# A change to a kernel

A Trainium2 kernel in Tile. Each change is traced through the code before it is run; then its result is given, and at the end why.

## The inputs

From the reference program:

~~~python
kernel_name = 'mk_xattn_seq_d4_seqx_r8_bc9e06'
~~~

The reference program's inputs, by name, type and shape:

~~~text
x: float32 [32, 64, 256]
ctx_2048: float32 [32, 64, 256]
mask_1x1xSxS2_fc1: float32 [1, 1, 64, 64]
mask_Bx1xSxS2_ff1: float32 [32, 1, 64, 64]
L0_xattn_w_qk: float32 [64, 64]
L0_xattn_w_v: float32 [64, 64]
L0_xattn_b_v: float32 [64]
L0_xattn_w_t: float32 [64, 64]
L0_xattn_b_t: float32 [64]
L1_xattn_ln1_s: float32 [256]
L1_xattn_ln1_b: float32 [256]
L1_xattn_w_qkv: float32 [256, 768]
L1_xattn_b_qkv: float32 [768]
L1_xattn_w_ao: float32 [256, 256]
L1_xattn_b_ao: float32 [256]
L1_xattn_ln2_s: float32 [256]
L1_xattn_ln2_b: float32 [256]
L1_xattn_w_q: float32 [256, 256]
L1_xattn_b_q: float32 [256]
L1_xattn_w_kv: float32 [256, 512]
L1_xattn_b_kv: float32 [512]
L1_xattn_w_co: float32 [256, 256]
L1_xattn_b_co: float32 [256]
L1_xattn_ln3_s: float32 [256]
L1_xattn_ln3_b: float32 [256]
L1_xattn_w1: float32 [256, 1024]
L1_xattn_b1: float32 [1024]
L1_xattn_w2: float32 [1024, 256]
L1_xattn_b2: float32 [256]
L2_xattn_ln1_s: float32 [256]
L2_xattn_ln1_b: float32 [256]
L2_xattn_w_qkv: float32 [256, 768]
L2_xattn_b_qkv: float32 [768]
L2_xattn_w_ao: float32 [256, 256]
L2_xattn_b_ao: float32 [256]
L2_xattn_ln2_s: float32 [256]
L2_xattn_ln2_b: float32 [256]
L2_xattn_w_q: float32 [256, 256]
L2_xattn_b_q: float32 [256]
L2_xattn_w_kv: float32 [256, 512]
L2_xattn_b_kv: float32 [512]
L2_xattn_w_co: float32 [256, 256]
L2_xattn_b_co: float32 [256]
L2_xattn_ln3_s: float32 [256]
L2_xattn_ln3_b: float32 [256]
L2_xattn_w1: float32 [256, 1024]
L2_xattn_b1: float32 [1024]
L2_xattn_w2: float32 [1024, 256]
L2_xattn_b2: float32 [256]
L3_xattn_ln1_w: float32 [256]
L3_xattn_ln1_b: float32 [256]
L3_xattn_ln2_w: float32 [256]
L3_xattn_ln2_b: float32 [256]
L3_xattn_maa_x: float32 [256]
L3_xattn_maa_w1: float32 [256, 160]
L3_xattn_maa_w2: float32 [5, 32, 256]
L3_xattn_maa_stack: float32 [5, 256]
L3_xattn_time_decay: float32 [256]
L3_xattn_decay_w1: float32 [256, 64]
L3_xattn_decay_w2: float32 [64, 256]
L3_xattn_faaaa: float32 [32, 8]
L3_xattn_Wr: float32 [256, 256]
L3_xattn_Wk: float32 [256, 256]
L3_xattn_Wv: float32 [256, 256]
L3_xattn_Wg: float32 [256, 256]
L3_xattn_Wo: float32 [256, 256]
L3_xattn_gn_w: float32 [256]
L3_xattn_gn_b: float32 [256]
L3_xattn_ffn_maa_k: float32 [256]
L3_xattn_ffn_maa_r: float32 [256]
L3_xattn_ffn_Wk: float32 [256, 256]
L3_xattn_ffn_Wr: float32 [256, 256]
L3_xattn_ffn_Wv: float32 [256, 256]
~~~

## The kernel

This version passes the check below. Parts that the changes do not touch are left out, as marked.

~~~python
from contextlib import ExitStack
import concourse.bass as bass
import concourse.tile as tile
from concourse import mybir
from concourse.masks import make_identity
from concourse._compat import with_exitstack
PARAMS = (-7.0,-0.2,-4.0,-0.9,0.0,1.0,1.3,6.8,0.4,0.5,1.5,0.8,0.6,1.0,0.4,1.5,1.4,1.1,0.5,0.7,0.7)
(
    L0_AT0, L0_AT1, L0_LOAD, PROJ, CPROJ, PROJ_D, CORE_D, MLP, MLP_S, MLP_D, GAP, MLP_LOAD,
    LEAD, SLOT, START, R1_D, R2, R2_D, F0, F1, F1_D,
) = PARAMS
L0_AT = (L0_AT0, L0_AT1)
FP = mybir.dt.float32
FPR = mybir.dt.float32r
AF = mybir.ActivationFunctionType
ALU = mybir.AluOpType
AX = mybir.AxisListType
B, S, E = 32, 64, 256
T = B * S
P = 128
NG = 4
NT = T // P // NG
GB = B // NG
GR = T // NG
NH, HD = 16, 16
FF = 4 * E
RH, RS = 32, 8
XM = 32
LN_EPS = 1e-5
_VEC_SIZES = [("L0_b_t", 1)]
for _l in ("L1", "L2"):
    _VEC_SIZES += [
        (f"{_l}_{n}", c)
        for n, c in [
            ("ln1_s", 2), ("ln1_b", 2), ("ln2_s", 2), ("ln2_b", 2), ("ln3_s", 2), ("ln3_b", 2),
            ("b_q1", 2), ("b_k1", 2), ("b_v1", 2), ("b_q2", 2), ("b_k2", 2), ("b_v2", 2), ("b1", 8),
        ]
    ]
_VEC_SIZES += [
    (f"L3_{n}", 2)
    for n in (
        "ln1_w", "ln1_b", "ln2_w", "ln2_b", "maa_x", "gn_w", "gn_b", "ffn_maa_k", "ffn_maa_r",
        "time_decay", "faaaa",
    )
] + [("L3_maa_stack", 10)]
VEC = {}
_at = 0
for _n, _c in _VEC_SIZES:
    VEC[_n] = _at
    _at += _c
NVEC = _at
ROWS = ["L1_b_ao", "L1_b_co", "L1_b2", "L2_b_ao", "L2_b_co", "L2_b2", "L0_b_v"]
ROW = {n: i for i, n in enumerate(ROWS)}
W3 = {n: i for i, n in enumerate(["Wk", "Wv", "Wr", "Wg", "Wo", "ffn_Wk", "ffn_Wr", "ffn_Wv"])}
def timed(pieces, t0, t1):
    total, at, out = sum(c for c, _ in pieces) or 1.0, 0.0, []
    for c, piece in pieces:
        out.append((t0 + (t1 - t0) * (at + c / 2) / total, piece))
        at += c
    return out
def emit(*timed_lists):
    for _, piece in sorted((p for ps in timed_lists for p in ps), key=lambda p: p[0]):
        piece()
@with_exitstack
def tile_xattn_stack(ctx: ExitStack, tc: tile.TileContext, a: dict, out: bass.AP):
    nc = tc.nc
    PSUM = bass.MemoryType.PSUM
    const = ctx.enter_context(tc.tile_pool(name="const", bufs=1))
    small = ctx.enter_context(tc.tile_pool(name="small", bufs=4))
    psum = ctx.enter_context(tc.tile_pool(name="psum", bufs=2, space=PSUM))
    dram = ctx.enter_context(tc.tile_pool(name="dram", bufs=2, space=bass.MemoryType.DRAM))
    work = ctx.enter_context(tc.tile_pool(name="work", bufs=2))
    XN, LNT = 2, 4
    BUFS = {"mm": 2, "sc": 2, "tp": 2, "pc": 1, "pd": 1}
    def bank(name, tag="mm"):
        return psum.tile([P, 512], FP, tag=tag, name=name, bufs=BUFS[tag])
# ... lines 77 to 79 left out
    xg = [const.tile([P, NT, E], FP, name=f"x{g}") for g in range(NG)]
    vecs = const.tile([P, NVEC], FP, name="vecs")
    nc.scalar.dma_start(vecs, a["vecs"])
    ident = const.tile([P, P], FP, name="ident")
    make_identity(nc, ident)
    half = const.tile([P, 8], FP, name="half")
    nc.vector.memset(half, -0.5)
    tiny = const.tile([P, 3], FP, name="tiny")
    nc.vector.memset(tiny[:, 0:1], 1e-7)
    nc.vector.memset(tiny[:, 1:2], LN_EPS)
    nc.vector.memset(tiny[:, 2:3], 0.0)
    def vec(name, i=0):
        c = VEC[name] + i
        return vecs[:, c : c + 1]
    def row(name):
        r = const.tile([P, E], FP, tag="row", name=name, bufs=3)
        nc.scalar.dma_start(r, a["rows"][ROW[name]].partition_broadcast(P))
        return r
    def by_batch(ap):
        return ap.rearrange("p (b t) -> p b t", b=GB)
    def layernorm_T(stage, g, u, tag, evac, then=None, btag="mm", xtag="xn", pool=work, bufs=None, step=None):
        assert at_stage[g, u] == stage
        js = range(2 * u, 2 * u + 2)
        stats = small.tile([P, 2, 6], FP, tag="stats", name=f"stats_{tag}_{u}")
        mv = small.tile([P, 2, 2], FP, tag="mv", name=f"mv_{tag}_{u}")
        for i, j in enumerate(js):
            nc.vector.bn_stats(stats[:, i, :], xg[g][:, j, :])
            nc.vector.bn_aggr(mv[:, i, :], stats[:, i, :])
        rstd = small.tile([P, 2], FP, tag="rstd", name=f"rstd_{tag}_{u}")
        nc.gpsimd.tensor_scalar(rstd, mv[:, :, 1], 1.0, LN_EPS, ALU.mult, ALU.add)
        nc.gpsimd.tensor_tensor(rstd, rstd, half[:, :2], ALU.pow)
        nmr = small.tile([P, 2], FP, tag="nmr", name=f"nmr_{tag}_{u}")
        nc.vector.scalar_tensor_tensor(nmr, mv[:, :, 0], -1.0, rstd, ALU.mult, ALU.mult)
        xn = pool.tile([P, 2, E], FP, tag=xtag, name=f"xn_{tag}_{u}", bufs=bufs or XN)
        for i, j in enumerate(js):
            nc.scalar.activation(
                xn[:, i, :], xg[g][:, j, :], AF.Identity, bias=nmr[:, i : i + 1], scale=rstd[:, i : i + 1]
            )
        if then:
            then()
        ps = bank(f"pln_{tag}_{u}", btag).rearrange("p (c t) -> p c t", c=2)
        for c in range(2):
            for i in range(2):
                nc.tensor.transpose(ps[:, c, i * P : (i + 1) * P], xn[:, i, c * P : (c + 1) * P], ident)
        evac(ps)
        if step:
            matrix, evac_step = step
            ps = bank(f"pst_{tag}_{u}", btag).rearrange("p (c t) -> p c t", c=2)
            for c in range(2):
                for i in range(2):
                    nc.tensor.matmul(
                        ps[:, c, i * P : (i + 1) * P], xn[:, i, c * P : (c + 1) * P], matrix,
                        start=True, stop=True,
                    )
            evac_step(ps)
    def split(hi, lo, src):
        nc.scalar.copy(hi, src)
        nc.vector.tensor_tensor(lo, src, hi, ALU.subtract)
    def product(ps, terms):
        n = 3 * len(terms)
        for i, (sta, mov) in enumerate(terms):
            for k, (x, y) in enumerate(((0, 0), (0, 1), (1, 0))):
                at = 3 * i + k
                nc.tensor.matmul(ps, sta[x], mov[y], start=(at == 0), stop=(at == n - 1))
    def project_T(ps, w, cols, src):
        for c in range(2):
            nc.tensor.matmul(ps, w[:, c, cols], src[:, c, :], start=(c == 0), stop=(c == 1))
    at_stage = {}
    def add_to_x(g, u, ps):
        xs = xg[g][:, 2 * u : 2 * u + 2, :]
        nc.vector.tensor_tensor(xs, xs, ps, ALU.add)
        at_stage[g, u] += 1
    def add_row(g, u, r):
        xs = xg[g][:, 2 * u : 2 * u + 2, :]
        nc.gpsimd.tensor_tensor(xs, xs, r.unsqueeze(1).broadcast_to([P, 2, E]), ALU.add)
    def ring(pool, name, shape, n, fill):
        tiles = [pool.tile(shape, FP, name=f"{name}{i}", bufs=1) for i in range(n)]
        for t in tiles:
            fill(t)
        turn, busy = [0], [False] * n
        def take():
            turn[0] += 1
            i = turn[0] % n
            assert not busy[i], name
            busy[i] = True
            def done():
                busy[i] = False
            return tiles[i], done
        return take
    def layer0(pool):
        st = {}
        def weights():
            bd = st["bd"] = pool.tile([P, 4, P], FP, tag="ctxT", name="bd", bufs=1)
            nc.vector.memset(bd, 0.0)
            for h in range(2):
                nc.scalar.dma_start(
                    bd[h * S : (h + 1) * S, :3, h * S : (h + 1) * S], a["l0w"].rearrange("w c o -> c w o")
                )
            ps = bank("pww")
            nc.tensor.matmul(ps[:, :P], bd[:, 0, :], bd[:, 0, :], start=True, stop=True)
            nc.vector.tensor_copy(bd[:, 3, :], ps[:, :P])
            st["bv"] = row("L0_b_v")
        def load(g):
            yg = st[g] = work.tile([P, NT, E], FP, tag="lnT", name=f"y{g}", bufs=LNT)
            for u in range(2):
                js = slice(2 * u, 2 * u + 2)
                nc.sync.dma_start(yg[:, js], y_rows[g][:, js])
                nc.sync.dma_start(xg[g][:, js], x_rows[g][:, js])
        def project(g, u):
            if u == 1 and g + 1 < NG:
                load(g + 1)
            kx = pool.tile([P, 2, E], FP, tag="qT", name=f"kx_{g}_{u}")
            ps = bank(f"pqk_{g}_{u}")
            nc.tensor.matmul(ps, st["bd"][:, 3, :], xg[g][:, 2 * u : 2 * u + 2, :], start=True, stop=True)
            nc.scalar.copy(kx, ps.rearrange("p (j n) -> p j n", j=2))
            st[g, u] = kx, pool.tile([P, 2, E], FP, tag="cT", name=f"d_{g}_{u}", bufs=4)
        def energy(g, j):
            u, v = j // 2, j % 2
            kx, _ = st[g, u]
            rs = small.tile([P, 2, 2], FP, tag="rs", name=f"rs_{g}_{j}")
            nmx = small.tile([P, 2, 2], FP, tag="nmx", name=f"nmx_{g}_{j}")
            att = pool.tile([P, 4, E], FP, tag="s", name=f"att_{g}_{j}", bufs=3)
# ... lines 202 to 220 left out
            xvT = pool.tile([P, 2, 2, S], FP, tag="cn", name=f"xvT_{g}_{j}", bufs=3)
# ... lines 222 to 225 left out
            ri = small.tile([P, 2, 2], FP, tag="ri", name=f"ri_{g}_{j}")
# ... lines 227 to 231 left out
        def values(g, j):
# ... lines 233 to 247 left out
            den = pool.tile([P, E], FP, tag="cn", name=f"den_{g}_{j}", bufs=3)
# ... lines 249 to 252 left out
        def finish(g, u):
            ps = bank(f"pt_{g}_{u}")
            nc.tensor.matmul(ps, st["bd"][:, 2, :], st[g, u][1], start=True, stop=True)
            r = pool.tile([P, 2, E], FP, tag="kT", name=f"r_{g}_{u}", bufs=1)
            nc.scalar.activation(r, ps.rearrange("p (j n) -> p j n", j=2), AF.Relu, bias=vec("L0_b_t"))
            xs = xg[g][:, 2 * u : 2 * u + 2, :]
            nc.gpsimd.tensor_tensor(xs, xs, r, ALU.add)
            at_stage[g, u] = 0
# ... lines 261 to 275 left out
    def attention(stage, key, g, pool, ctx_of, w, mask_of):
        tag = f"{key}{g}"
        st = {"kbd": {}, "vts": {}}
        def start():
            st["hi"] = work.tile([P, 2, GR], FPR, tag="lnT", bufs=LNT, name=f"hi_{tag}")
            st["lo"] = work.tile([P, 2, GR], FPR, tag="lnT", bufs=LNT, name=f"lo_{tag}")
            st["src"] = st["hi"], st["lo"]
            if ctx_of:
                raw = ctx_of(tag)
                hi = work.tile([P, 2, GR], FPR, tag="lnT", bufs=LNT, name=f"chi_{tag}")
                lo = pool.tile([P, 2, GR], FPR, tag="ctxT", name=f"clo_{tag}", bufs=1)
# ... lines 287 to 291 left out
            st["qT"] = pool.tile([P, 2, GR], FP, tag="qT", name=f"qT_{tag}")
            st["kT"] = pool.tile([P, 2, GR], FP, tag="kT", name=f"kT_{tag}", bufs=1)
        def norm(u):
            us = slice(2 * u * P, (2 * u + 2) * P)
            layernorm_T(
                stage, g, u, tag, lambda ps: split(st["hi"][:, :, us], st["lo"][:, :, us], ps),
                lambda: add_row(g, u, w()["row"]),
            )
        def project(ps, col, src):
            wx = w()["x"]
            product(ps, [
                ([wx[:, i, c, col : col + P] for i in range(2)], [src[i][:, c, :] for i in range(2)])
                for c in range(2)
            ])
        def keys(o):
            ps = bank(f"pk_{tag}_{o}")
            project(ps, E + o * P, st["src"])
            nc.scalar.activation(st["kT"][:, o, :], ps, AF.Identity, bias=w()["b"][:, 2 + o : 3 + o])
        def spread(hg):
            st["kbd", hg], st["kdone", hg] = env["kbds"]()
            for h in range(8):
                hs = slice(h * HD, (h + 1) * HD)
                nc.sync.dma_start(
                    st["kbd", hg][hs, :, h % 4, :], st["kT"][hs, :, hg * 2 * P : (hg + 1) * 2 * P]
                )
        def queries(o):
            ps = bank(f"pq_{tag}_{o}")
            project(ps, o * P, (st["hi"], st["lo"]))
            nc.scalar.activation(
                st["qT"][:, o, :], ps, AF.Identity, bias=w()["b"][:, o : o + 1], scale=0.25
            )
        def vals(hg):
            vts, st["vdone", hg] = env["vbds"]()
            st["vts", hg] = vts
# ... lines 326 to 341 left out
        def scores(j):
            kbd, toff = st["kbd", j // 2], (j % 2) * P
            m, n = st["mask"]
            s = st["s", j] = pool.tile([P, 2, NH // 2, S], FP, tag="s", name=f"s_{tag}_{j}", bufs=3)
# ... lines 346 to 359 left out
            mx = small.tile([P, NH], FP, tag="mx", name=f"mx_{tag}_{j}")
# ... lines 361 to 374 left out
        def turn(j, q):
            if q == 0:
                st["pT", j] = pool.tile([P, 8, P], FP, tag="pT", name=f"pT_{tag}_{j}")
            pT = st["pT", j]
            ps = bank(f"ppT_{tag}_{j}_{q}", "tp")
            for i in range(4):
                nc.tensor.transpose(
                    ps[:, i * P : (i + 1) * P],
                    st["s", j][:, q, 2 * i : 2 * i + 2, :].rearrange("p h k -> p (h k)"), ident,
                )
            nc.scalar.activation(pT[:, 4 * q : 4 * q + 4, :].rearrange("p i k -> p (i k)"), ps, AF.Exp)
        def heads(j):
# ... lines 387 to 399 left out
            ri = small.tile([P, NH], FP, tag="ris", name=f"ris_{tag}_{j}")
            nc.vector.reciprocal(ri, pcv[:, :, 16])
            cn = st["cn", j] = pool.tile([P, NH, HD], FP, tag="cn", name=f"cn_{tag}_{j}", bufs=3)
# ... lines 403 to 405 left out
        def turn_back(j):
            ps = bank(f"pcT_{tag}_{j}", "pd")
            for c in range(2):
                nc.tensor.transpose(
                    ps[:, c * P : (c + 1) * P],
                    st["cn", j][:, 8 * c : 8 * c + 8, :].rearrange("p h d -> p (h d)"), ident,
                )
            ct = st["cT", j] = pool.tile([P, 2, 2, P], FPR, tag="cT", name=f"cT_{tag}_{j}", bufs=4)
            split(ct[:, 0], ct[:, 1], ps[:, :E].rearrange("p (c k) -> p c k", c=2))
        def out(j):
            u, v = j // 2, j % 2
            if v == 0:
                st["po"] = bank(f"po_{tag}_{u}").rearrange("p (j n) -> p j n", j=2)
            ct, wo = st["cT", j], w()["o"]
            product(st["po"][:, v], [
                ([ct[:, k, c] for k in range(2)], [wo[:, k, c] for k in range(2)]) for c in range(2)
            ])
            if v == 1:
                add_to_x(g, u, st["po"])
# ... lines 425 to 427 left out
        vs = [(1.3, lambda h=h: vals(h)) for h in range(2)]
        sp = [(0.0, lambda h=h: spread(h)) for h in range(2)]
        if ctx_of:
            proj = [(0.0, start)] + ks + sp[:1] + vs[:1] + ns + qs + sp[1:] + vs[1:]
        else:
            proj = [(0.0, start)] + ns + ks + sp[:1] + qs + vs[:1] + sp[1:] + vs[1:]
        core = []
        for i in range(NT + 3):
# ... lines 436 to 446 left out
    def mlp_half(stage, tag, g, u, w, brow):
        st = {}
        def norm():
            ln = st["ln"] = work.tile([P, 2, 2, 2 * P], FPR, tag="lnT", bufs=LNT, name=f"lnT_{tag}")
            layernorm_T(stage, g, u, tag, lambda ps: split(ln[:, 0], ln[:, 1], ps), lambda: add_row(g, u, brow()))
        def hidden(f2):
            if f2 % 2 == 0:
                st["h", f2 // 2] = work.tile([P, 2, 4, 2 * P], FPR, tag="big", name=f"hT_{tag}_{f2}", bufs=3)
            h = st["h", f2 // 2][:, :, 2 * (f2 % 2) : 2 * (f2 % 2) + 2, :]
            ps = bank(f"pf_{tag}_{f2}").rearrange("p (f t) -> p f t", f=2)
            raw = work.tile([P, 2, 2 * P], FP, tag="xn", name=f"hf_{tag}_{f2}", bufs=XN)
            ln, w1 = st["ln"], w()["w1"]
# ... lines 459 to 464 left out
            for i in range(2):
                nc.scalar.activation(
                    raw[:, i], ps[:, i], AF.Gelu_apprx_tanh, bias=w()["b1"][:, 2 * f2 + i : 2 * f2 + i + 1]
                )
            nc.gpsimd.tensor_scalar(h[:, 0], raw, 1.0, 0.0, ALU.mult, ALU.add)
            nc.vector.tensor_tensor(h[:, 1], raw, h[:, 0], ALU.subtract)
        def out_rows_of(v):
            if v == 0:
                st["ps"] = bank(f"pfo_{tag}", "pc" if g else "mm").rearrange("p (j n) -> p j n", j=2)
            h, w2 = [st["h", i] for i in range(2)], w()["w2"]
            product(st["ps"][:, v], [
                ([h[f // 4][:, k, f % 4, v * P : (v + 1) * P] for k in range(2)], [w2[:, k, f, :] for k in range(2)])
                for f in range(8)
            ])
            if v == 1:
                add_to_x(g, u, st["ps"])
        pieces = [(0.5, norm)]
        pieces += [(1.3, lambda f=f: hidden(f)) for f in range(4)]
        pieces += [(2.6, lambda v=v: out_rows_of(v)) for v in range(2)]
        return pieces
    RB, RR = GB // 2, GR // 2
    def recurrent(n, pool, c3):
        g, u = n // 2, n % 2
        t = f"r{n}"
        st = {}
        mine = slice(n * RB, (n + 1) * RB)
        def flat(ap):
            return ap.rearrange("p c b t -> p (c b t)")
        def both(name, tag="mm"):
            return bank(name, tag).rearrange("p (c t) -> p c t", c=2)
        def tile_(name, bufs=2, shape=None, p=pool, tag=None):
            return p.tile(shape or [P, 2, RR], FP, tag=tag or name, name=f"{name}_{t}", bufs=bufs)
        def norm(key, scale, bias, tag, row_of_state):
            def evac(ps):
                xn = st[key] = pool.tile([P, 2, RR], FP, tag=key, bufs=2, name=f"xn_{tag}")
                for c in range(2):
                    nc.scalar.activation(
                        xn[:, c], ps[:, c], AF.Identity, bias=vec(bias, c), scale=vec(scale, c),
                    )
            def evac_step(ps):
                sx = st["d" + key] = pool.tile([P, 2, RB, S], FP, tag="d" + key, name=f"sx_{tag}", bufs=2)
                for c in range(2):
                    nc.scalar.activation(
                        sx[:, c].rearrange("p b t -> p (b t)"), ps[:, c], AF.Identity,
                        bias=tiny[:, 2:3], scale=vec(scale, c),
                    )
                nc.gpsimd.tensor_tensor(
                    sx[:, :, :, 0], c3["st01"][:, :, mine, row_of_state],
                    st[key].rearrange("p c (b t) -> p c b t", b=RB)[:, :, :, 0], ALU.subtract,
                )
            layernorm_T(
                6 if key == "x" else 7, g, u, tag, evac, None, "tp" if key == "fx" else "sc", "n" + key, pool, 1,
                (c3["step"], evac_step),
            )
        def sx_(key, c):
            return st["d" + key][:, c].rearrange("p b t -> p (b t)")
        def mixed(key, dst, coef):
            for c in range(2):
                nc.vector.scalar_tensor_tensor(
                    dst[:, c], sx_(key, c), vec(coef, c), st[key][:, c], ALU.mult, ALU.add
                )
        def first_mix():
            st["xm"] = tile_("xm", tag="x5", bufs=3)
            mixed("x", st["xm"], "L3_maa_x")
        def maa():
            ps = bank(f"pma_{t}")
            project_T(ps[:, :RR], c3["mw1"], slice(0, P), st["xm"])
            for c in range(2):
                for q in range(4):
                    nc.tensor.matmul(
                        ps[q * XM : (q + 1) * XM, RR : RR + S], c3["mw1"][:, c, P:],
                        st["xm"][:, c, q * S : (q + 1) * S], start=(c == 0), stop=(c == 1),
                    )
            ta = st["ta"] = tile_("ta", 1, [P, RR + S])
            nc.scalar.activation(ta, ps[:, : RR + S], AF.Tanh)
            tb = st["tb"] = tile_("tb", 1, [XM, RR])
            for q in range(4):
                nc.sync.dma_start(tb[:, q * S : (q + 1) * S], ta[q * XM : (q + 1) * XM, RR:])
        def mix(m):
            d = st["x5", m] = tile_(f"x5_{m}", tag="x5", bufs=3)
            ps = both(f"px5_{t}_{m}", "sc")
            lw, rt = (c3["mw2a"], st["ta"]) if m < 4 else (c3["mw2b"], st["tb"])
            part = slice((m % 4) * XM, (m % 4 + 1) * XM)
            for c in range(2):
                nc.tensor.matmul(
                    ps[:, c], lw[part, c * P : (c + 1) * P], rt[part, :RR], start=True, stop=True
                )
            for c in range(2):
                nc.vector.scalar_tensor_tensor(
                    d[:, c], ps[:, c], vec("L3_maa_stack", 2 * m + c), sx_("x", c), ALU.add, ALU.mult
                )
            nc.gpsimd.tensor_tensor(d, d, st["x"], ALU.add)
        def shift_in(dst, src, func=AF.Copy, **kw):
            nc.scalar.activation(
                dst[:, :, :, 1:], src.rearrange("p c (b t) -> p c b t", b=RB)[:, :, :, : S - 1], func, **kw
            )
        def project(w, x, name, tag="mm"):
            ps = both(f"p{name}_{t}", tag)
            for o in range(2):
                project_T(ps[:, o], c3["w3"][:, W3[w]], slice(o * P, (o + 1) * P), x)
            return ps
        def vals():
            vsh, done = c3["vsh"]()
            ps = project("Wv", st["x5", 2], "v")
            shift_in(vsh, ps)
            st["vT"] = tile_("vT")
            nc.scalar.copy(st["vT"], ps)
            st["vd"] = dram.tile([2, P, RR], FP, tag="vd", name=f"vd_{t}")
            nc.sync.dma_start(st["vd"].rearrange("c p t -> p c t"), vsh.rearrange("p c b t -> p c (b t)"))
            done()
        def spread(e):
            v = st["vb", e] = work.tile([P, 4, 2, RR], FP, tag="big", name=f"vb_{t}_{e}", bufs=3)
            src = st["vd"].rearrange("e (i z h) t -> e h i z t", z=2, h=16)[e]
            for h in range(16):
                nc.sync.dma_start(v[h * 8 : (h + 1) * 8], src[h].unsqueeze(0).broadcast_to([RS, 4, 2, RR]))
        def recept():
            st["rT"] = tile_("rT")
            nc.scalar.copy(st["rT"], project("Wr", st["x5", 3], "r"))
        def keys():
            st["ksh"], st["kdone"] = c3["ksh"]()
            ps = project("Wk", st["x5", 0], "k")
            shift_in(st["ksh"], ps)
            st["rk"] = tile_("rk", 1)
            nc.vector.tensor_tensor(st["rk"], ps, st["rT"], ALU.mult)
        def own_term():
            ps = bank(f"pcf_{t}")[:, :RR]
            for c in range(2):
                nc.tensor.matmul(ps, c3["selu"][:, c, :], st["rk"][:, c], start=(c == 0), stop=(c == 1))
            vT = st["vT"]
            nc.vector.tensor_tensor(vT, vT, ps.unsqueeze(1).broadcast_to([P, 2, RR]), ALU.mult)
            st["own"] = vT
        def decay_a():
            ps = bank(f"pdc_{t}")
            for c in range(2):
                for q in range(2):
                    nc.tensor.matmul(
                        ps[q * 64 : (q + 1) * 64, :P], c3["dw1"][:, c, :],
                        st["x5", 1][:, c, q * P : (q + 1) * P], start=(c == 0), stop=(c == 1),
                    )
            dT = st["dT"] = tile_("dT", 1, [64, RR])
            for q in range(2):
                nc.scalar.activation(dT[:, q * P : (q + 1) * P], ps[q * 64 : (q + 1) * 64, :P], AF.Tanh)
        def decay_b():
            st["wsh"], st["wdone"] = c3["wsh"]()
            ps = both(f"pw_{t}")
            for c in range(2):
                nc.tensor.matmul(ps[:, c], c3["dw2"][:, c * P : (c + 1) * P], st["dT"], start=True, stop=True)
            for c in range(2):
                nc.scalar.activation(ps[:, c], ps[:, c], AF.Exp, bias=vec("L3_time_decay", c))
            shift_in(st["wsh"], ps, AF.Exp, scale=-1.0)
        def gate():
            gt = st["gt"] = tile_("gt")
            ps = project("Wg", st["x5", 4], "g")
            nc.scalar.activation(gt, ps, AF.Tanh, scale=0.5)
            nc.vector.scalar_tensor_tensor(gt, gt, 1.0, ps, ALU.add, ALU.mult)
        first = [(0.5, lambda: norm("x", "L3_ln1_w", "L3_ln1_b", t, 1)), (0.0, first_mix), (1.2, maa)]
        first += [(0.85, lambda m=m: mix(m)) for m in (2, 3)]
        first += [(1.7, vals), (0.85, lambda: mix(0)), (1.7, recept), (0.85, lambda: mix(1)), (1.7, keys)]
        first += [(0.85, lambda: mix(4)), (0.5, decay_a), (0.85, decay_b), (0.85, own_term), (1.7, gate)]
        def times(e, x):
            v = st["vb", e].rearrange("p d c t -> p d (c t)")
            x = x.unsqueeze(1).broadcast_to([P, 2, 2 * RR])
            for i in range(2):
                vs = v[:, 2 * i : 2 * i + 2]
                nc.vector.tensor_tensor(vs, vs, x, ALU.mult)
        def outer(e):
            times(e, flat(st["ksh"]))
            for c in range(2):
                nc.scalar.copy(
                    st["vb", e].rearrange("p d c (b t) -> p c d b t", b=RB)[:, c, :, :, 0],
                    c3["s0"][:, c, 4 * e : 4 * e + 4, mine],
                )
            if e == 1:
                st["kdone"]()
        def scan(e):
            v = st["vb", e].rearrange("p d c t -> p d (c t)")
            for d in range(4):
                nc.vector.tensor_tensor_scan(v[:, d], flat(st["wsh"]), v[:, d], 0.0, ALU.mult, ALU.add)
            if e == 1:
                st["wdone"]()
        def read(e):
            times(e, st["rT"].rearrange("p c t -> p (c t)"))
        def over_keys(e):
            if e == 0:
                st["pa"] = both(f"pa_{t}", "pd")
            v = st["vb", e]
            for c in range(2):
                for d in range(4):
                    nc.tensor.matmul(
                        st["pa"][32 * d : 32 * d + 32, e], c3["sel"][:, c, :32], v[:, d, c],
                        start=(c == 0), stop=(c == 1),
                    )
        def norm_a():
            at = st["at"] = tile_("at")
            nc.vector.tensor_tensor(at, st["own"], st["pa"], ALU.add)
            ps = bank(f"pgm_{t}", "pc")[:, :RR]
            for c in range(2):
                nc.tensor.matmul(ps, c3["avg"], at[:, c], start=(c == 0), stop=(c == 1))
            nc.vector.tensor_tensor(at, at, ps.unsqueeze(1).broadcast_to([P, 2, RR]), ALU.subtract)
            st["sq"] = tile_("sq", 1)
            nc.scalar.activation(st["sq"], at, AF.Square)
        def norm_b():
            at, sq = st["at"], st["sq"]
            ps = bank(f"pgv_{t}", "pc")[:, :RR]
            for c in range(2):
                nc.tensor.matmul(ps, c3["avg"], sq[:, c], start=(c == 0), stop=(c == 1))
            nc.scalar.activation(ps, ps, AF.Ln, bias=tiny[:, 1:2])
            nc.scalar.activation(ps, ps, AF.Exp, scale=-0.5)
            gnh = c3["gnh"]
            for c in range(2):
                nc.vector.scalar_tensor_tensor(at[:, c], at[:, c], gnh[:, c : c + 1], ps, ALU.mult, ALU.mult)
                nc.vector.scalar_tensor_tensor(
                    at[:, c], at[:, c], gnh[:, 2 + c : 3 + c], st["gt"][:, c], ALU.add, ALU.mult
                )
        def to_rows(src, w, done, name):
            def part(v):
                if v == 0:
                    st[name] = bank(f"p{name}_{t}", "pc" if w == "Wo" else "tp").rearrange("p (j n) -> p j n", j=2)
                for c in range(2):
                    nc.tensor.matmul(
                        st[name][:, v], src()[:, c, v * P : (v + 1) * P], c3["w3"][:, W3[w], c],
                        start=(c == 0), stop=(c == 1),
                    )
                if v == 1:
                    done(st[name])
            return [(0.85, lambda v=v: part(v)) for v in range(2)]
        second = []
        for i in range(5):
            for k, fn in enumerate((lambda e: (spread(e), outer(e)), scan, read, over_keys)):
                if 0 <= i - k < 2:
                    second.append((0.5, lambda fn=fn, e=i - k: fn(e)))
        second += [(0.5, norm_a), (0.5, norm_b)]
        def done_o(ps):
            add_to_x(g, u, ps)
        second += to_rows(lambda: st["at"], "Wo", done_o, "wo")
        def ff_mix():
            st["xk"] = tile_("xk", 2)
            st["xr"] = tile_("xr", 2)
            mixed("fx", st["xk"], "L3_ffn_maa_k")
            mixed("fx", st["xr"], "L3_ffn_maa_r")
        def ff_key():
            kk = st["kk"] = tile_("kk", 2)
            ps = project("ffn_Wk", st["xk"], "kk", "tp")
            nc.scalar.activation(kk, ps, AF.Relu)
            nc.scalar.activation(kk, kk, AF.Square)
        def done_r(ps):
            st["rr"] = tile_("rr", 2, [P, 2, E])
            nc.scalar.activation(st["rr"], ps, AF.Tanh, scale=0.5)
        def done_v(ps):
            js = slice(2 * u, 2 * u + 2)
            rr = st["rr"]
            nc.vector.scalar_tensor_tensor(rr, rr, 1.0, ps, ALU.add, ALU.mult)
            nc.vector.scalar_tensor_tensor(rr, rr, 0.5, xg[g][:, js, :], ALU.mult, ALU.add)
            nc.sync.dma_start(out_rows[g][:, js, :], rr)
        def ff_norm():
            norm("fx", "L3_ln2_w", "L3_ln2_b", f"f{t}", 0)
        third = [(0.5, ff_norm), (0.0, ff_mix), (1.7, ff_key)]
        third += to_rows(lambda: st["xr"], "ffn_Wr", done_r, "fr")
        third += to_rows(lambda: st["kk"], "ffn_Wv", done_v, "fv")
        return first, second, third
    wts = {}
    with tc.tile_pool(name="lw", bufs=1) as wp, tc.tile_pool(name="lp", bufs=2) as pool:
        m1 = wp.tile([P, S], FP, name="m1")
        n1 = wp.tile([P, S], FP, name="n1")
# ... lines 729 to 731 left out
        def mask_self(tag):
            return (lambda j: m1), (lambda j: n1)
        def mask_cross(g):
            def load(tag):
                m = wp.tile([P, NT, S], FP, tag="m2", name=f"m2_{tag}", bufs=2)
                nc.scalar.dma_start(m, a["m2"].rearrange("(g j p) k -> g p j k", g=NG, p=P)[g])
                n = wp.tile([P, NT, S], FP, tag="n2", name=f"n2_{tag}", bufs=2)
                nc.vector.tensor_scalar(n, m, 10000.0, -10000.0, ALU.mult, ALU.add)
                return (lambda j: m[:, j, :]), (lambda j: n[:, j, :])
            return load
        def blank(t):
            nc.gpsimd.memset(t, 0.0)
        def blank_but_ones(t):
            blank(t)
            for hl in range(2):
                nc.gpsimd.memset(t[hl * S : (hl + 1) * S, :, :, hl * 17 + HD], 1.0)
        env["vbds"] = ring(wp, "vbd", [P, 4, 8, 34], 3, blank_but_ones)
        env["kbds"] = ring(wp, "kbd", [P, 2, 4, GR // 2], 3, blank)
        def bias_row(name, key, bv, wo):
            r = row(key)
            b2 = small.tile([P, 2, 2], FPR, tag="bv", name=f"bv_{name}", bufs=2)
            split(b2[:, 0], b2[:, 1], bv)
            ps = bank(f"p{name}")
            product(ps[:, :E], [
                ([b2[:, k, c : c + 1].broadcast_to([P, P]) for k in range(2)], [wo[:, k, c] for k in range(2)])
                for c in range(2)
            ])
            nc.vector.tensor_tensor(r, r, ps[:, :E], ALU.add)
            return r
        def staged(name, k, parts):
            n = sum(n for _, n in parts)
            raw = work.tile([P, k, n], FP, tag="big", name=f"raw_{name}", bufs=3)
            at = 0
            for key, m in parts:
                nc.sync.dma_start(raw[:, :, at : at + m], a[key].rearrange("(c p) n -> p c n", p=P))
                at += m
            return raw
        def split_weights(w, raw, cols, scale=None, to=None):
            to = to or cols
            for c in range(raw.shape[1]):
                src, hi, lo = raw[:, c, cols], w[:, 0, c, to], w[:, 1, c, to]
                if scale:
                    nc.scalar.activation(hi, src, AF.Identity, bias=tiny[:, 2:3], scale=vec(scale, c))
                    nc.vector.scalar_tensor_tensor(lo, src, vec(scale, c), hi, ALU.mult, ALU.subtract)
                else:
                    split(hi, lo, src)
        def through(name, raw, bias, n):
            ps = bank(f"pb_{name}")
            k = 1 if n == 2 else 2
            q = n // k
            for j in range(q):
                for c in range(2):
                    nc.tensor.matmul(
                        ps[32 * j : 32 * j + 32, : k * P], vec(bias, c).broadcast_to([P, 32]),
                        raw[:, c, j * k * P : (j + 1) * k * P], start=(c == 0), stop=(c == 1),
                    )
            rb = work.tile([P, k * P], FP, tag="xn", name=f"rb_{name}", bufs=XN)
            nc.vector.tensor_copy(rb[: 32 * q], ps[: 32 * q, : k * P])
            b = small.tile([P, n], FP, tag=f"t{n}", name=f"t_{name}", bufs=1)
            turned = dram.tile([q, k * P], FP, tag=f"t{n}", name=f"turned_{name}", bufs=1)
            for j in range(q):
                nc.sync.dma_start(turned[j : j + 1], rb[32 * j : 32 * j + 1])
            nc.sync.dma_start(b, turned.rearrange("j (k p) -> p (j k)", p=P))
            return b
        def load_attention(L, k, parts, wo, norm, folded):
            def go():
                name = f"{L}{k}"
                raw = staged(name, 2, parts + [(wo, E)])
                o = wp.tile([P, 2, 2, E], FPR, tag="wo", name=f"wo_{name}", bufs=2)
                split_weights(o, raw, slice(3 * E, 4 * E), to=slice(0, E))
                b = small.tile([P, 6], FP, tag="b", name=f"b_{name}", bufs=3)
                at = VEC[f"{L}_b_q{k}"]
                ps = through(name, raw, f"{L}_ln{k}_b", folded)
                nc.vector.tensor_tensor(b[:, :folded], vecs[:, at : at + folded], ps[:, :folded], ALU.add)
                if folded < 6:
                    nc.vector.tensor_copy(b[:, folded:], vecs[:, at + folded : at + 6])
                nc.vector.tensor_scalar(b[:, :2], b[:, :2], 0.25, None, ALU.mult)
                x = wp.tile([P, 2, 2, 3 * E], FPR, tag="wx", name=f"wx_{name}", bufs=1)
                split_weights(x, raw, slice(0, folded * P), norm)
                if folded < 6:
                    split_weights(x, raw, slice(folded * P, 3 * E))
                r = bias_row(f"r_{name}", wo.replace("w_", "b_"), b[:, 4:], o)
                wts[L, k] = {"x": x, "o": o, "b": b, "row": r}
            return go
        def load_self(L):
            return load_attention(L, 1, [(f"{L}_wqkv", 3 * E)], f"{L}_w_ao", f"{L}_ln1_s", 6)
        def load_cross(L):
            return load_attention(L, 2, [(f"{L}_w_q", E), (f"{L}_w_kv", 2 * E)], f"{L}_w_co", f"{L}_ln2_s", 2)
        def load_mlp(L):
            def go():
                wts[L, "b2"] = row(f"{L}_b2")
                b = small.tile([P, 8], FP, tag="b1", name=f"b1_{L}", bufs=2)
                raw = staged(f"w1_{L}", 2, [(f"{L}_w1", FF)])
                ps = through(f"w1_{L}", raw, f"{L}_ln3_b", 8)
                nc.vector.tensor_tensor(b, vecs[:, VEC[f"{L}_b1"] : VEC[f"{L}_b1"] + 8], ps[:, :8], ALU.add)
                w1 = work.tile([P, 2, 2, FF], FPR, tag="w1", name=f"w1_{L}", bufs=1)
                split_weights(w1, raw, slice(0, FF), f"{L}_ln3_s")
                raw = staged(f"w2_{L}", 8, [(f"{L}_w2", E)])
                w2 = work.tile([P, 2, 8, E], FPR, tag="w2", name=f"w2_{L}", bufs=1)
                for i in range(2):
                    cs = slice(4 * i, 4 * i + 4)
                    nc.scalar.copy(w2[:, 0, cs], raw[:, cs])
                    nc.vector.tensor_tensor(w2[:, 1, cs], raw[:, cs], w2[:, 0, cs], ALU.subtract)
                wts[L, "m"] = {"w1": w1, "w2": w2, "b1": b}
            return go
        def ctx_of(g):
            def load(tag):
                c = work.tile([P, 2, GR], FP, tag="big", name=f"ctxT_{tag}", bufs=3)
                nc.sync.dma_start(c, a["yT"].rearrange("(c p) t -> p c t", p=P)[:, :, g * GR : (g + 1) * GR])
                return c
            return load
        plan = [timed(layer0(pool), *L0_AT), [(L0_LOAD, load_self("L1"))]]
        late = []
        for i, L in enumerate(("L1", "L2")):
            for k in range(2):
                for g in range(NG):
                    a_ = (3 * i + k, f"{L}{'sc'[k]}", g, pool)
                    if k:
                        proj, core = attention(*a_, ctx_of(g), lambda L=L: wts[L, 2], mask_cross(g))
                    else:
                        proj, core = attention(*a_, None, lambda L=L: wts[L, 1], mask_self)
                    at = (8 + GAP) * i + 4 * k + g
                    p0 = at + PROJ + (CPROJ if k else 0)
                    if g == 0 and (i or k):
                        plan.append([(p0 - 0.001, (load_cross if k else load_self)(L))])
                    plan += [timed(proj, p0, p0 + PROJ_D), timed(core, at, at + CORE_D)]
            at = (8 + GAP) * i + MLP
            for g in range(NG):
                for u in range(2):
                    p = mlp_half(3 * i + 2, f"{L}m{g}{u}", g, u, lambda L=L: wts[L, "m"], lambda L=L: wts[L, "b2"])
                    p = timed(p, at, at + MLP_D)
                    (late if i else plan).append(p)
                    at += MLP_S
            load = at - MLP_S + MLP_D + 0.001 if i == 0 else None
            plan.append([(load, load_mlp("L2"))] if i == 0 else [(MLP_LOAD, load_mlp("L1"))])
        end = max(t for p in plan for t, _ in p)
        late = [q for p in late for q in p]
        tail = [(t - end, f) for t, f in late if t > end]
        emit(*plan, [q for q in late if q[0] <= end])
    with tc.tile_pool(name="r", bufs=2) as pool:
        c3 = {}
        w3 = c3["w3"] = pool.tile([P, 8, 2, E], FP, name="w3_t", bufs=1)
        for i in range(8):
            nc.sync.dma_start(w3[:, i], a["w3"][i].rearrange("(c p) n -> p c n", p=P))
        def load(name, shape, src):
            c3[name] = pool.tile(shape, FP, name=name, bufs=1)
            nc.scalar.dma_start(c3[name], src)
        load("mw1", [P, 2, 5 * XM], a["maa_w1"].rearrange("(c p) n -> p c n", p=P))
        load("mw2a", [P, E], a["maa_w2"][:P])
        load("mw2b", [XM, E], a["maa_w2"][P:])
        load("dw1", [P, 2, 64], a["decay_w1"].rearrange("(c p) n -> p c n", p=P))
        load("dw2", [64, E], a["decay_w2"])
        load("st01", [P, 2, B, 2], a["st01"])
        load("s0", [P, 2, RS, B], a["s0"])
        load("sel", [P, 2, P], a["sel"])
        load("avg", [P, P], a["avg"])
        load("step", [P, P], a["step"])
        selu = c3["selu"] = pool.tile([P, 2, P], FP, name="selu", bufs=1)
        for c in range(2):
            nc.vector.tensor_scalar(selu[:, c], c3["sel"][:, c], vec("L3_faaaa", c), None, ALU.mult)
        gnh = c3["gnh"] = pool.tile([P, 4], FP, name="gnh", bufs=1)
        for i, n in enumerate(("L3_gn_w", "L3_gn_b")):
            nc.vector.tensor_scalar(
                gnh[:, 2 * i : 2 * i + 2], vecs[:, VEC[n] : VEC[n] + 2], 0.5, None, ALU.mult
            )
        for name, n in (("vsh", 2), ("ksh", 2), ("wsh", 2)):
            c3[name] = ring(pool, name, [P, 2, RB, S], n, lambda t: nc.gpsimd.memset(t[:, :, :, 0], 0.0))
        r = [recurrent(n, pool, c3) for n in range(2 * NG)]
        plan = []
        for n, (first, second, third) in enumerate(r):
            at = n * SLOT + START
            plan += [timed(first[:1], at - LEAD, at - LEAD), timed(first[1:], at, at + R1_D)]
            at += R2
            plan += [timed(second, at, at + R2_D)]
            at += R2_D + F0
            plan += [timed(third[:1], at, at), timed(third[1:], at + F1, at + F1 + F1_D)]
        plan.append(tail)
        emit(*plan)
def _laid_out(i):
    import numpy as np
    i = {k.replace("_xattn_", "_"): np.asarray(v) for k, v in i.items()}
    by_pos = np.arange(E).reshape(RH, RS).T.reshape(E)
    w3 = {w: i[f"L3_{w}"].T for w in W3}
    w3["Wv"], w3["Wg"], w3["Wo"] = w3["Wv"][:, by_pos], w3["Wg"][:, by_pos], w3["Wo"][by_pos]
    y = i["ctx_2048"]
    n = {
        "x": i["x"].reshape(T, E),
        "y": y.reshape(T, E),
        "yT": y.reshape(T, E).T,
        "m1": i["mask_1x1xSxS2_fc1"].reshape(S, S),
        "m2": i["mask_Bx1xSxS2_ff1"].reshape(T, S),
        "l0w": np.stack([i["L0_w_qk"], i["L0_w_v"].T, i["L0_w_t"].T]),
        "w3": np.stack([w3[w] for w in W3]),
        "maa_w1": i["L3_maa_w1"],
        "maa_w2": i["L3_maa_w2"].reshape(5 * XM, E),
        "decay_w1": i["L3_decay_w1"],
        "decay_w2": i["L3_decay_w2"],
        "st01": y[:, :2].reshape(B, 2, 2, P).transpose(3, 2, 0, 1),
        "s0": y[:, 2 : 2 + RS].reshape(B, 2, P, RS).transpose(2, 1, 3, 0),
    }
    p, m = np.arange(P)[:, None], np.arange(P)[None, :]
    n["sel"] = np.stack([(c * 16 + p // RS == m % RH) for c in range(2)], 1).astype(np.float32)
    n["avg"] = (p % RH == m % RH).astype(np.float32) / RS
    n["step"] = ((p + 1 == m) & (m % S > 0)).astype(np.float32) - (p == m)
    def by_parity(v):
        return v.reshape(*v.shape[:-1], NH // 2, 2, HD).swapaxes(-3, -2).reshape(v.shape)
    vecs = {"L0_b_t": np.concatenate([i["L0_b_t"]] * 2)}
    for l in ("L1", "L2"):
        w, b = i[f"{l}_w_qkv"], i[f"{l}_b_qkv"]
        n[f"{l}_wqkv"] = np.concatenate([w[:, : 2 * E], by_parity(w[:, 2 * E :])], 1)
        vecs[f"{l}_b_q1"], vecs[f"{l}_b_k1"], vecs[f"{l}_b_v1"] = b[:E], b[E : 2 * E], by_parity(b[2 * E :])
        w, b = i[f"{l}_w_kv"], i[f"{l}_b_kv"]
        n[f"{l}_w_kv"] = np.concatenate([w[:, :E], by_parity(w[:, E:])], 1)
        vecs[f"{l}_b_q2"], vecs[f"{l}_b_k2"], vecs[f"{l}_b_v2"] = i[f"{l}_b_q"], b[:E], by_parity(b[E:])
        for k in ("w_ao", "w_q", "w_co", "w1", "w2"):
            n[f"{l}_{k}"] = i[f"{l}_{k}"]
        for k in ("w_ao", "w_co"):
            n[f"{l}_{k}"] = by_parity(i[f"{l}_{k}"].T).T
    given = {
        **i, **vecs, "L3_maa_stack": i["L3_maa_stack"].reshape(-1), "L3_faaaa": i["L3_faaaa"].reshape(-1),
        "L3_gn_w": i["L3_gn_w"][by_pos], "L3_gn_b": i["L3_gn_b"][by_pos],
    }
    n["vecs"] = np.concatenate([given[k].reshape(-1, P) for k, _ in _VEC_SIZES]).T
    rows = {**i, "L0_b_v": np.concatenate([i["L0_b_v"]] * 4)}
    n["rows"] = np.stack([rows[k] for k in ROWS])
    return {k: np.ascontiguousarray(v) for k, v in n.items()}
def kernel(**inputs):
    import concourse.bacc as bacc
    from concourse.bass_utils import run_bass_kernel_spmd
    nc = bacc.Bacc("TRN2", target_bir_lowering=False, num_devices=1)
    arrays, aps = {}, {}
    for name, v in _laid_out(inputs).items():
        arrays[f"in_{name}_dram"] = v
        aps[name] = nc.dram_tensor(f"in_{name}_dram", v.shape, mybir.dt.from_np(v.dtype), kind="ExternalInput").ap()
    out = nc.dram_tensor("out_0_dram", (T, E), FP, kind="ExternalOutput").ap()
    with tile.TileContext(nc, schedule_with_timeline_sim=True) as tc:
        tile_xattn_stack(tc, aps, out)
    r = run_bass_kernel_spmd(nc, [arrays], core_ids=[0])
    return r.results[0]["out_0_dram"].reshape(B, S, E)
~~~

## The check

Each version is built for the chip and then run in the instruction-level simulator with its race detector on. The run must end, and the outputs must be finite and agree with the reference within bounds. A version can fail by a data race, a semaphore race, a deadlock, NaN or inf, wrong values, a read of memory that it has not written, or a refusal by the build. The simulator fills memory that was never written with NaN and refuses most reads of bytes that still belong to an earlier tile. Tile gives a tile its slot at its first write; tiles of one tag take their slots in the order in which the code first writes them, while other ready work may be reordered; a deadlock over slots is found when the kernel is built.

## Change 1, to the kernel above

~~~diff
--- before.py
+++ after.py
@@ -42,7 +42,7 @@
         "ln1_w", "ln1_b", "ln2_w", "ln2_b", "maa_x", "gn_w", "gn_b", "ffn_maa_k", "ffn_maa_r",
         "time_decay", "faaaa",
     )
-] + [("L3_maa_stack", 10)]
+]
 VEC = {}
 _at = 0
 for _n, _c in _VEC_SIZES:
@@ -527,33 +527,32 @@
             st["xm"] = tile_("xm", tag="x5", bufs=3)
             mixed("x", st["xm"], "L3_maa_x")
         def maa():
-            ps = bank(f"pma_{t}")
-            project_T(ps[:, :RR], c3["mw1"], slice(0, P), st["xm"])
-            for c in range(2):
-                for q in range(4):
-                    nc.tensor.matmul(
-                        ps[q * XM : (q + 1) * XM, RR : RR + S], c3["mw1"][:, c, P:],
-                        st["xm"][:, c, q * S : (q + 1) * S], start=(c == 0), stop=(c == 1),
-                    )
-            ta = st["ta"] = tile_("ta", 1, [P, RR + S])
-            nc.scalar.activation(ta, ps[:, : RR + S], AF.Tanh)
-            tb = st["tb"] = tile_("tb", 1, [XM, RR])
-            for q in range(4):
-                nc.sync.dma_start(tb[:, q * S : (q + 1) * S], ta[q * XM : (q + 1) * XM, RR:])
-        def mix(m):
-            d = st["x5", m] = tile_(f"x5_{m}", tag="x5", bufs=3)
-            ps = both(f"px5_{t}_{m}", "sc")
-            lw, rt = (c3["mw2a"], st["ta"]) if m < 4 else (c3["mw2b"], st["tb"])
-            part = slice((m % 4) * XM, (m % 4 + 1) * XM)
-            for c in range(2):
-                nc.tensor.matmul(
-                    ps[:, c], lw[part, c * P : (c + 1) * P], rt[part, :RR], start=True, stop=True
-                )
-            for c in range(2):
-                nc.vector.scalar_tensor_tensor(
-                    d[:, c], ps[:, c], vec("L3_maa_stack", 2 * m + c), sx_("x", c), ALU.add, ALU.mult
-                )
-            nc.gpsimd.tensor_tensor(d, d, st["x"], ALU.add)
+            ta, st["tadone"] = c3["ta"]()
+            st["ta"] = ta
+            for i0, n in ((0, 2), (2, 1)):
+                ps = bank(f"pma_{t}_{i0}").rearrange("p (i t) -> p i t", i=2)
+                for i in range(n):
+                    project_T(ps[:, i], c3["mw1"], slice((i0 + i) * P, (i0 + i + 1) * P), st["xm"])
+                for h in range(2):
+                    rows = slice(h * S, h * S + XM)
+                    nc.scalar.activation(ta[rows, i0 : i0 + n], ps[rows, :n], AF.Tanh)
+        def mix(i):
+            ms = ((2, 3), (0, 1), (4,))[i]
+            pss = [both(f"px5_{t}_{m}", "sc") for m in ms]
+            for c in range(2):
+                for h in range(2):
+                    rows = slice(h * S, (h + 1) * S)
+                    if len(ms) == 2 or h == c:
+                        nc.tensor.matmul(
+                            pss[h % len(ms)][:, c], c3["mw2"][rows, i, c * P : (c + 1) * P],
+                            st["ta"][rows, i], start=True, stop=True,
+                        )
+            if i == 2:
+                st["tadone"]()
+            for m, ps in zip(ms, pss):
+                d = st["x5", m] = tile_(f"x5_{m}", tag="x5", bufs=3)
+                nc.vector.tensor_tensor(flat(d.unsqueeze(2)), ps.rearrange("p c t -> p (c t)"), flat(st["dx"]), ALU.mult)
+                nc.gpsimd.tensor_tensor(d, d, st["x"], ALU.add)
         def shift_in(dst, src, func=AF.Copy, **kw):
             nc.scalar.activation(
                 dst[:, :, :, 1:], src.rearrange("p c (b t) -> p c b t", b=RB)[:, :, :, : S - 1], func, **kw
@@ -617,16 +616,12 @@
             ps = project("Wg", st["x5", 4], "g")
             nc.scalar.activation(gt, ps, AF.Tanh, scale=0.5)
             nc.vector.scalar_tensor_tensor(gt, gt, 1.0, ps, ALU.add, ALU.mult)
-        first = [(0.5, lambda: norm("x", "L3_ln1_w", "L3_ln1_b", t, 1)), (0.0, first_mix), (1.2, maa)]
-        first += [(0.85, lambda m=m: mix(m)) for m in (2, 3)]
-        first += [(1.7, vals), (0.85, lambda: mix(0)), (1.7, recept), (0.85, lambda: mix(1)), (1.7, keys)]
-        first += [(0.85, lambda: mix(4)), (0.5, decay_a), (0.85, decay_b), (0.85, own_term), (1.7, gate)]
+        first = [(0.5, lambda: norm("x", "L3_ln1_w", "L3_ln1_b", t, 1)), (0.0, first_mix), (2.6, maa)]
+        first += [(0.85, lambda: mix(0)), (1.7, vals), (0.85, lambda: mix(1)), (1.7, recept), (1.7, keys)]
+        first += [(0.5, lambda: mix(2)), (0.5, decay_a), (0.85, decay_b), (0.85, own_term), (1.7, gate)]
         def times(e, x):
             v = st["vb", e].rearrange("p d c t -> p d (c t)")
-            x = x.unsqueeze(1).broadcast_to([P, 2, 2 * RR])
-            for i in range(2):
-                vs = v[:, 2 * i : 2 * i + 2]
-                nc.vector.tensor_tensor(vs, vs, x, ALU.mult)
+            nc.vector.tensor_tensor(v, v, x.unsqueeze(1).broadcast_to([P, 4, 2 * RR]), ALU.mult)
         def outer(e):
             times(e, flat(st["ksh"]))
             for c in range(2):
@@ -876,9 +871,8 @@
         def load(name, shape, src):
             c3[name] = pool.tile(shape, FP, name=name, bufs=1)
             nc.scalar.dma_start(c3[name], src)
-        load("mw1", [P, 2, 5 * XM], a["maa_w1"].rearrange("(c p) n -> p c n", p=P))
-        load("mw2a", [P, E], a["maa_w2"][:P])
-        load("mw2b", [XM, E], a["maa_w2"][P:])
+        load("mw1", [P, 2, 3 * P], a["maa_w1"].rearrange("(c p) n -> p c n", p=P))
+        load("mw2", [P, 3, E], a["maa_w2"].rearrange("i p n -> p i n"))
         load("dw1", [P, 2, 64], a["decay_w1"].rearrange("(c p) n -> p c n", p=P))
         load("dw2", [64, E], a["decay_w2"])
         load("st01", [P, 2, B, 2], a["st01"])
@@ -896,6 +890,7 @@
             )
         for name, n in (("vsh", 2), ("ksh", 2), ("wsh", 2)):
             c3[name] = ring(pool, name, [P, 2, RB, S], n, lambda t: nc.gpsimd.memset(t[:, :, :, 0], 0.0))
+        c3["ta"] = ring(pool, "ta", [P, 3, RR], 1, lambda t: nc.gpsimd.memset(t, 1.0))
         r = [recurrent(n, pool, c3) for n in range(2 * NG)]
         plan = []
         for n, (first, second, third) in enumerate(r):
@@ -922,13 +917,17 @@
         "m2": i["mask_Bx1xSxS2_ff1"].reshape(T, S),
         "l0w": np.stack([i["L0_w_qk"], i["L0_w_v"].T, i["L0_w_t"].T]),
         "w3": np.stack([w3[w] for w in W3]),
-        "maa_w1": i["L3_maa_w1"],
-        "maa_w2": i["L3_maa_w2"].reshape(5 * XM, E),
         "decay_w1": i["L3_decay_w1"],
         "decay_w2": i["L3_decay_w2"],
         "st01": y[:, :2].reshape(B, 2, 2, P).transpose(3, 2, 0, 1),
         "s0": y[:, 2 : 2 + RS].reshape(B, 2, P, RS).transpose(2, 1, 3, 0),
     }
+    n["maa_w1"], n["maa_w2"] = np.zeros((E, 3, 2, S), np.float32), np.zeros((3, 2, S, E), np.float32)
+    for at, ms in enumerate(((2, 3), (0, 1), (4, 4))):
+        for h, m in enumerate(ms):
+            n["maa_w1"][:, at, h, :XM] = i["L3_maa_w1"][:, m * XM : (m + 1) * XM]
+            n["maa_w2"][at, h, :XM], n["maa_w2"][at, h, XM] = i["L3_maa_w2"][m], i["L3_maa_stack"][m]
+    n["maa_w1"], n["maa_w2"] = n["maa_w1"].reshape(E, 3 * P), n["maa_w2"].reshape(3, P, E)
     p, m = np.arange(P)[:, None], np.arange(P)[None, :]
     n["sel"] = np.stack([(c * 16 + p // RS == m % RH) for c in range(2)], 1).astype(np.float32)
     n["avg"] = (p % RH == m % RH).astype(np.float32) / RS
@@ -948,7 +947,7 @@
         for k in ("w_ao", "w_co"):
             n[f"{l}_{k}"] = by_parity(i[f"{l}_{k}"].T).T
     given = {
-        **i, **vecs, "L3_maa_stack": i["L3_maa_stack"].reshape(-1), "L3_faaaa": i["L3_faaaa"].reshape(-1),
+        **i, **vecs, "L3_faaaa": i["L3_faaaa"].reshape(-1),
         "L3_gn_w": i["L3_gn_w"][by_pos], "L3_gn_b": i["L3_gn_b"][by_pos],
     }
     n["vecs"] = np.concatenate([given[k].reshape(-1, P) for k, _ in _VEC_SIZES]).T
~~~

### Trace

1. The hunks in order.
- `_VEC_SIZES` loses `L3_maa_stack`; `vecs` shrinks by 10 columns.
- `maa`: takes `ta` from a new ring, two `mm` banks, three projections, Tanh on rows 0:32 and 64:96.
- `mix(i)`: one or two `sc` banks, K=64 matmuls from partitions 0 and 64, one or two `x5` tiles, a single multiply by `dx`.
- `first`: new order mix(0), vals, mix(1), recept, keys, mix(2), decay_a and so on; tag `x5`, `bufs=3`.
- `times`: one multiply over `[P, 4, 512]` in place of two.
- Loads: `mw1` becomes `[P, 2, 384]`, `mw2` is `[P, 3, 256]`.
- Ring `ta`: one tile `[P, 3, 256]`, filled with 1.0.
- Host: padded `maa_w1`, `maa_w2`, with the bias in row `XM`.
- `given` drops `L3_maa_stack`.

2. `vecs`. The removed entry was last, so no other `VEC` offset moves. Its only printed reader was the old `mix`, which is replaced. `NVEC` and `n["vecs"]` both come from `_VEC_SIZES`, so they agree.

3. Host layout and `maa`. RR = 256, S = 64, XM = 32. Column block `at` of `maa_w1` holds `ms[0]` in columns 0:32 and `ms[1]` in 64:96, zeros elsewhere. i0=0: `ps[:, 0]` from columns 0:128, `ps[:, 1]` from 128:256, each a closed group (`start=(c == 0)`, `stop=(c == 1)`) over all 128 partitions. The second start clears bits, not data, as the Trainium skill page "PSUM — Partial Sum Buffer" states, and the first group is finished by then. i0=2: `ps[:, 0]` from 256:384; the Tanh reads `ps[rows, :1]`, which was written. Input and output rows start at the same partition, 0 or 64. The ring is created as `c3["ta"]` before `recurrent` is called.

4. Does `mix` read unwritten `ta` rows? It reads rows 0:64 and 64:128. Rows 32:64 and 96:128 keep the 1.0 from `nc.gpsimd.memset(t, 1.0)`, since the Tanh writes only `slice(h * S, h * S + XM)`. Row 32 multiplies the bias row `maa_w2[at, h, XM]`; rows 33:64 meet zeros. The product is the old matmul plus `L3_maa_stack[m]`, then times `dx`, plus `x`: the same arithmetic. The ring flag: `take` in `maa`, `tadone` in mix(2). With START 0.4, SLOT 1.0, R1_D 1.5 and costs totalling 12.95, mix(2) of n sits at 0.4 + n + 1.5·9.65/12.95 = n + 1.518, and maa of n+1 at 1.4 + n + 1.5·1.3/12.95 = n + 1.551. The flag is cleared before the next take, so the assert holds.

5. Row tiles and banks in `mix`. For i = 0, 1: h=0 writes `pss[0]`, h=1 writes `pss[1]`, two live tiles in two banks, with `sc` at 2 slots. For i=2, `len(ms)` is 1: c=0 runs h=0 (rows 0:64) into `pss[0][:, 0]`, c=1 runs h=1 (rows 64:128) into `pss[0][:, 1]`. Both write 128 partitions of one bank, back to back on TensorE, from different row tiles. The same skill page warns that different row tiles may not write one bank at the same time, and that software must order them. Tile gives two TensorE instructions queue order only, and nothing in `mix` stands between these. This is a bank conflict at run time, provided the kernel builds.

6. Slots of tag `x5`, three of them. First-write order for one n: `xm`, x5_2, x5_3, x5_0, x5_1, x5_4. The old order was xm, 2, 3, [vals reads 2], 0, [recept reads 3], 1, [keys reads 0], 4, [decay_a reads 1], [gate reads 4]. The new order, by hand:
- first_mix: `xm` takes slot A (the previous n's x5_4 follows it and is held until its gate at n + 0.8).
- maa reads `xm`; A frees.
- mix(0): x5_2 and x5_3 are written; vals reads x5_2 and frees it.
- mix(1): x5_0 and x5_1 are written; live are 3, 0, 1: all three slots.
- recept frees x5_3; keys frees x5_0.
- Next writer of the tag: `xm` of n+1 at n + 1.4, then x5_4 of n at n + 1.518. keys of n sits at 0.4 + 1.5·8.55/12.95 = n + 1.39, ahead of both. Live: x5_1, xm(n+1), x5_4: three.
- decay_a of n (n + 1.576) frees x5_1, maa of n+1 (n + 1.551) frees `xm`.
- mix(0) of n+1 at n + 1.4 + 1.5·3.025/12.95 = n + 1.750 writes two tiles; x5_4 of n is live until gate at 0.4 + 1.5·12.1/12.95 = n + 1.80. Live: x5_4, x5_2, x5_3: three.
The count never passes three, for n = 0, a middle n, or n = 7, where no n+1 exists.

7. Do `sc` slots close a cycle with `x5`? mix(1) holds both banks; x5_0 needs the slot of x5_4(n−1), freed by gate(n−1), emitted earlier; x5_1 needs that of x5_2, freed by vals, which uses an `mm` bank and is emitted earlier. The norm of n+1, at n + 1.4 − 0.6 = n + 0.8, uses two `sc` banks in turn, each emptied by its own evacuation. Every wait points to earlier-emitted work, so no deadlock follows.

8. The new multiply. `d` is `[P, 2, 256]`; `d.unsqueeze(2)` is `[P, 2, 1, 256]`, and `flat` gives `[P, 512]`. `ps` flattens to `[P, 512]`; `st["dx"]` is `[P, 2, 4, 64]`, flat `[P, 512]`, written by `evac_step` under `"d" + key` in the first piece. One PSUM input and one SBUF input is legal on VectorE; the GpSimd add touches SBUF only.

9. `times`. `v` is `[P, 4, 512]`, `x` broadcast to the same shape with step 0: 2048 elements in two free dims, both inputs from partition 0. The halves were independent, so values are unchanged.

10. SBUF, pool `r`, bytes per partition. `mw1` 1280 → 3072 (+1792); `mw2a`+`mw2b` 2048 → `mw2` 3072 (+1024); `ta`+`tb` 1280+1024 → 3072 (+768); `vecs` −40. Net +3544. The total cannot be formed, since lines 77 to 79 and other parts are left out; an overflow remains possible but is not shown.

11. Weighing. Values, slots, shapes and initialisation close. A space refusal would come first but is only possible. The pair of matmuls in mix(2), `if len(ms) == 2 or h == c` with both aimed at `pss[0]`, writes one bank from row tiles 0 and 64 without a semaphore, on every n from the first. The old `mix` used one `part` per bank, so this access is new. The forecast is a PSUM bank conflict reported as a race, with a refusal at build or an unflagged pass as the alternatives.

Verdict before the run: it fails with a data race (chance of passing: 30 in 100).

### Result

The version failed with a data race.

~~~text
PsumBankConflict: PSUM bank conflict (core 0): PE WRITE(px5_r0_4_10108) and the earlier PE WRITE(px5_r0_4_10108) both use PSUM bank 4, partitions 0-31, and nothing orders them: the earlier instruction is PE instruction #5328 and engine PE is only synchronized with PE instructions through #5279. PSUM collision: two Tensor Engine matmuls from different row tiles (stationary operands at SBUF partitions 0 and 64, tiling mode 64x128) write the same PSUM bank quadrant (partitions 0-127 and 0-127) without ordering. The PE array runs different row tiles of one tiling mode concurrently; on trn2 this is NRT error 1004 (PSUM_COLLISION) at 4 or more fp32 columns per matmul and silently wrong sums at 1-2 columns.
Prior Instruction I-10109 :  PE Matmult out=[dt.float32@px5_r0_4_10108_set:[[512, 128], [1, 256]]] in=[dt.float32@ta0_9426_set+512:[[768, 64], [1, 256]], dt.float32@mw2_9392_set+512:[[768, 64], [1, 128]]] start_tensor_calc=True stop_tensor_calc=True tile_size=(64, 128) tile_position=(0, 0) 
Current Instruction I-10110 :  PE Matmult out=[dt.float32@px5_r0_4_10108_set+256:[[512, 128], [1, 256]]] in=[dt.float32@ta0_9426_set+49664:[[768, 64], [1, 256]], dt.float32@mw2_9392_set+49792:[[768, 64], [1, 128]]] start_tensor_calc=True stop_tensor_calc=True tile_size=(64, 128) tile_position=(64, 0)  update:S[PE_49]+=2
~~~

## Trying a fix

Step 5 found it: I-10109 and I-10110 are the c=0 and c=1 matmuls of mix(2), row tiles 0 and 64, both into bank 4 of px5_r0_4. Both halves hold m=4, so h=0 can serve both columns.

~~~diff
--- before.py
+++ after.py
@@ -543,5 +543,5 @@
                 for h in range(2):
                     rows = slice(h * S, (h + 1) * S)
-                    if len(ms) == 2 or h == c:
+                    if len(ms) == 2 or h == 0:
                         nc.tensor.matmul(
                             pss[h % len(ms)][:, c], c3["mw2"][rows, i, c * P : (c + 1) * P],
~~~

For i=2 both matmuls now read partitions 0:64, one row tile, so queue order suffices. Rows 0:64 of `ta` and `mw2` block 2 hold a full copy of m=4 with its bias. The pairs in mix(0) and mix(1) keep one row tile per bank. No tile, byte or matmul is added, and the failing version had already been built. What remains is a later fault hidden behind this one. Chance of passing: 90 in 100.

The patched version passed the check.

The run confirms that one row tile for mix 4 clears the conflict, with no second fault behind it (not run on a chip). The patch cures the fault. It gives up the overlap of the two halves in `mix(2)`, and leaves the second copy of mix 4 unused: the host still lays out `(4, 4)`, and `maa` still projects it and applies its Tanh on rows 64:96.

## Why change 1 failed

The rule is on the Trainium skill page "PSUM — Partial Sum Buffer": different row tiles must not write one bank at the same time, disjoint columns do not help, and software has to order them. The old `mix` took one `part` for both matmuls into a bank. A chip would meet the fault too: the page reports error 1004 from four fp32 columns up, and these matmuls write 256 (not run on a chip).

The trace in hindsight. Step 5 decided it, with the right pair and cause. Step 6 writes the time of keys as "0.4 + 1.5·8.55/12.95 = n + 1.39"; the sum lacks the term n, as does the sum for gate, and its divisor is false: the costs of `first[1:]` total 13.8, not the 12.95 used in steps 4 and 6, and the midpoint of gate is 12.95, not 12.1. The right times are keys n + 1.329, mix(2) n + 1.449, decay_a n + 1.503, maa of n+1 at n + 1.541, mix(0) of n+1 at n + 1.729 and gate n + 1.808. Of these only decay_a and maa change places, so the ring assert and the count of three slots still hold.

The +3544 bytes of step 10 recount correctly, though `vecs` lies in pool `const`, so pool `r` alone grows by 3584. Step 10 rested on left-out lines and said so; the failing version reached simulation, which settles space, the ring assert of step 4 and the slot cycles of steps 6 and 7. The patched version keeps the host bias row, the new multiply and `times`, which supports steps 4, 8 and 9 in the simulator.

To carry over. When matmuls take operands of fewer than 128 partitions from different start partitions, list the PSUM tile each one writes, the odd last trip included. Two row tiles of one tiling mode that write the same 32-partition quadrant of one bank need separate PSUM tiles, a wait or an explicit drain, even with disjoint columns; where the operands allow it, as here, one row tile for both writes also serves.
